# A change to a kernel

A Trainium2 kernel in raw Bass. Each change is traced through the code before it is run; then its result is given, and at the end why.

## The inputs

From the reference program:

~~~python
kernel_name = 'mk_macaron_d2_jaxref_r8_d0eea1'
~~~

The reference program's inputs, by name, type and shape:

~~~text
L0_attn_hidden_states: float32 [16, 512, 128]
L0_attn_Wq: float32 [128, 128]
L0_attn_bq: float32 [128]
L0_attn_Wk: float32 [128, 128]
L0_attn_bk: float32 [128]
L0_attn_Wv: float32 [128, 128]
L0_attn_bv: float32 [128]
L0_attn_Wo: float32 [128, 128]
L0_attn_bo: float32 [128]
L0_attn_ln_w: float32 [128]
L0_attn_ln_b: float32 [128]
L0_ffn_W: float32 [128, 128]
L0_ffn_b: float32 [128]
L0_ffn_V_r: float32 [128, 32]
L0_ffn_C: float32 [128, 32]
L1_attn_Wq: float32 [128, 128]
L1_attn_bq: float32 [128]
L1_attn_Wk: float32 [128, 128]
L1_attn_bk: float32 [128]
L1_attn_Wv: float32 [128, 128]
L1_attn_bv: float32 [128]
L1_attn_Wo: float32 [128, 128]
L1_attn_bo: float32 [128]
L1_attn_src_blocks: int32 [3]
L1_attn_tgt_blocks: int32 [3]
L1_ffn_gate_w: float32 [8, 128]
L1_ffn_w1: float32 [8, 128, 128]
L1_ffn_w2: float32 [8, 128, 128]
L1_ffn_w3: float32 [8, 128, 128]
L1_ffn_w1s: float32 [1, 128, 128]
L1_ffn_w2s: float32 [1, 128, 128]
L1_ffn_w3s: float32 [1, 128, 128]
~~~

## The kernel

This version passes the check below. Parts that the changes do not touch are left out, as marked.

~~~python
from contextlib import ExitStack
import numpy as np
import concourse.bass as bass
from concourse import mybir
F32 = mybir.dt.float32
F32R = mybir.dt.float32r
I32 = mybir.dt.int32
U32 = mybir.dt.uint32
ALU = mybir.AluOpType
ACT = mybir.ActivationFunctionType
AX_X = mybir.AxisListType.X
P = 128
NB = 16
S = 512
TC = S // P
NH = 16
HD = P // NH
NG = 4
ROWS = 32
NE = 8
PAIRS = 5
MASK_BLOCK = 64
NJ = S // MASK_BLOCK
TOKENS_OF_BLOCK = MASK_BLOCK // NH
EPS = 1e-5
RSQRT_GUESS = float(0x5F3759DF)
B_RING = 0
RING = 4
B_UT = 4
B_TP = 5
B_SIDE = 6
ADD0 = 3 * HD
def signals(nc, ctx, prefix, names):
    return {n: ctx.enter_context(nc.semaphore(f"{prefix}_{n}")) for n in names.split()}
W_FIRST = 2 * NG
WINDOWS = 3 * NG
MAX_AT = {2: (0, 0), 3: (0, 1), 4: (0, 2), 5: (0, 3),
          6: (1, 0), 7: (1, 1), 8: (1, 2), 9: (1, 3)}
SLOTS = 16
QUADS = 3
AT_PV, AT_SUMS, AT_TURN, AT_DIVIDE, AT_STATE, AT_QUERY = 1, 2, 3, 4, 7, 8
AT_ROWS_IN, AT_ROWS, AT_ROWS_OUT = 0, 10, 11
SPLIT = 6
WEIGHTS = (1.0, 0.95)
LN_STEPS = 4
INV_STEPS = 6
GATE_STEPS = 5
STACK_STEPS = 3
class Side:
    def __init__(self, steps):
        self.steps, self.credit, self.reached = steps, 0.0, set()
    def step(self):
        mark = next(self.steps, DONE)
        if mark:
            self.reached.add(mark)
    def slot(self, weight, held):
        self.credit += weight
        while self.credit >= 1:
            self.credit -= 1
            if not (held and HOLD in self.reached):
                self.step()
    def run_to(self, mark):
        while not {mark, DONE} & self.reached:
            self.step()
SECOND_MADE, HOLD, DONE = "second made", "hold", "done"
def idle(n):
    for _ in range(n):
        yield
def weight(w):
    return WEIGHTS[w in MAX_AT]
FFN_SIGNALS = "ln_ready xt_psum xt_ready y_ready xb_ready y_added"
MOE_SIGNALS = ("ln_ready xt_psum xt_ready logits_ready shifted exped gates_ready gu_ready tanh_ready "
               "h_ready ht_ready ht_copied down_ready added")
PRE_SIGNALS = ("x1_ready ln_ready xt_psum xt_ready qkv_psum v_ready hi_ready extra_ready dup_ready lo_ready "
               "op_psum op_act op_dve res_ready")
OUT_SIGNALS = "ot_psum ot_ready y_ready"
WIN_SIGNALS = ("st_ready exp_done pv_done ut_copied sm_ready sm_read tp_full tp_read state_ready qt_ready "
               "mx_ready qm_ready o0_ready")
class Plan:
    def __init__(self, parts):
        self.active = [w for w in range(WINDOWS) if ("first" if w < W_FIRST else "second") in parts]
        self.maxes = [w for w in MAX_AT if ("first", "second")[MAX_AT[w][0]] in parts]
        self.ring = []
        for w in range(WINDOWS):
            for u in range(SLOTS):
                if w in self.active:
                    self.ring.append(("st", w, u))
                if w in self.maxes:
                    self.ring.append(("sm", w, u))
        self.place = {unit: i for i, unit in enumerate(self.ring)}
    def rank(self, w):
        return sum(v < w for v in self.active)
    def max_rank(self, w):
        return sum(v < w for v in self.maxes)
    def number(self, unit):
        kind, w, i = unit
        return SLOTS * (self.rank(w) if kind == "st" else self.max_rank(w)) + i
    def bank(self, unit):
        return B_RING + self.place[unit] % RING
    def last_in_bank(self, unit):
        i = self.place[unit]
        return self.ring[i - RING] if i >= RING else None
def build(nc, x, ffn_wT, ffn_vT, ffn_cT, ffn_b, wqkv0, bqkv0, wo0, bo0, lnw, lnb,
          wqkv1, bqkv1, wo1, bo1, src, tgt, gateT, w13, w2, ident, consts, out):
    with ExitStack() as ctx:
        def sb(name, shape, dt=F32):
            return ctx.enter_context(nc.sbuf_tensor(name, shape, dt))
        ps = ctx.enter_context(nc.psum_tensor("ps", [P, 8, 512], F32))
        id_sb = sb("id_sb", [P, P])
# ... lines 110 to 121 left out
        w13_sb = sb("w13_sb", [P, (NE + 1) * 2 * P])
        w2_sb = sb("w2_sb", [P, NE + 1, P])
# ... lines 124 to 131 left out
        R = sb("R", [P, TC, P])
        xn = sb("xn", [P, TC, P])
        xT = sb("xT", [P, S])
        O = [sb(f"O{i}", [P, TC, P]) for i in range(2)]
        stats = sb("stats", [P, TC, 6])
# ... lines 137 to 140 left out
        stack = sb("stack", [P, TC * NH, ROWS])
        qstack = sb("qstack", [P, TC * NG, ROWS])
        extra = sb("extra", [P, 4, NJ])
        kpad = [sb(f"kpad{i}", [P, NH, S], F32R) for i in range(2)]
        qT = [sb(f"qT{i}", [P, NG * S], F32R) for i in range(2)]
        v_sb = [sb(f"v_sb{i}", [P, TC, NH, ROWS]) for i in range(2)]
        vT_all = sb("vT_all", [P, NG * S])
        qkv = vT_all[:, 0:TC * 2 * P].rearrange("p (c x) -> p c x", c=TC)
        squares = vT_all[:, TC * 2 * P:2 * TC * 2 * P].rearrange("p (c x) -> p c x", c=TC)
        probs = sb("probs", [P, QUADS, NG, S])
        uts = sb("uts", [P, S])
        mx = sb("mx", [P, TC * NG, ROWS])
        negmax = sb("negmax", [P, TC, NG])
        rden = sb("rden", [P, TC * NG])
        st8 = sb("st8", [P, TC * NG, HD])
        th = [sb(f"th{i}", [P, 2 * P]) for i in range(2)]
        hb = [sb(f"hb{i}", [P, 2 * P]) for i in range(2)]
        hT = [sb(f"hT{i}", [P, 2 * P]) for i in range(2)]
        lmax = sb("lmax", [P, TC])
        el = sb("el", [P, TC, NE])
        pr = sb("pr", [P, TC, NE])
        top = sb("top", [P, TC, 8])
        idx = sb("idx", [P, TC, 8], U32)
        idxf = sb("idxf", [P, TC, 8])
        first = sb("first", [P, TC, NE])
        second = sb("second", [P, TC, NE])
        gate = sb("gate", [P, TC, NE + 1])
        gate_half = sb("gate_half", [P, TC, NE + 1])
        gate_sq = sb("gate_sq", [P, TC, NE + 1])
        loaded = ctx.enter_context(nc.semaphore("loaded"))
        zeroed = ctx.enter_context(nc.semaphore("zeroed"))
        prep = ctx.enter_context(nc.semaphore("prep"))
        weff_psum = ctx.enter_context(nc.semaphore("weff_psum"))
        loads = [
            (id_sb[:], ident), (con[:], consts), (weff[:], ffn_wT), (vT[:], ffn_vT), (cT[:], ffn_cT),
            (wqkv[0][:], wqkv0), (wqkv[1][:], wqkv1), (wo[0][:], wo0), (wo[1][:], wo1),
            (lnw_sb[:], lnw), (lnb_sb[:], lnb), (gate_sb[:], gateT), (w13_sb[:], w13), (w2_sb[:], w2),
            (bqkv[0][:], bqkv0.partition_broadcast(P)), (bqkv[1][:], bqkv1.partition_broadcast(P)),
            (bo[0][:], bo0.partition_broadcast(P)), (bo[1][:], bo1.partition_broadcast(P)),
# ... lines 180 to 182 left out
        with nc.Block() as setup:
            @setup.sync
            def _(sp):
                for dst, source in loads:
                    sp.dma_start(dst, source).then_inc(loaded, 16)
                sp.wait_ge(loaded, 16 * len(loads))
            @setup.gpsimd
            def _(pool):
                zero = [extra[:], kpad[0][:].bitcast(F32), kpad[1][:].bitcast(F32), v_sb[0][:], qstack[:], mx[:],
                        gate[:], x_next[:], x_a[:], x_b[:], O[0][:], O[1][:]]
                for t in zero:
                    nc.gpsimd.memset(t, 0.0).then_inc(zeroed, 1)
                pool.wait_ge(zeroed, len(zero))
                nc.gpsimd.memset(extra[:, 0, 0:1], 1.0).then_inc(zeroed, 1)
                nc.gpsimd.memset(v_sb[0][:, :, :, HD:HD + 1], 1.0).then_inc(zeroed, 1)
                nc.gpsimd.memset(gate[:, :, NE:NE + 1], 1.0).then_inc(zeroed, 1)
            @setup.tensor
            def _(pe):
                pe.wait_ge(loaded, 16 * len(loads))
                nc.tensor.matmul(ps[:, B_SIDE, 0:P], vT[:], cT[:], start=True, stop=True).then_inc(weff_psum, 1)
            @setup.vector
            def _(dve):
                n = [0]
                def link(ins):
                    n[0] += 1
                    ins.then_inc(prep, 1)
                    dve.wait_ge(prep, n[0])
                dve.wait_ge(loaded, 16 * len(loads))
                dve.wait_ge(weff_psum, 1)
                link(nc.vector.tensor_tensor(weff[:], ps[:, B_SIDE, 0:P], weff[:], ALU.add))
# ... lines 213 to 219 left out
                for r in range(3):
                    link(nc.vector.tensor_scalar(hit[:, r, :], con[:, 2 * NJ:3 * NJ], pairs_f[:, 1, r:r + 1], None,
                                                 ALU.is_equal))
                    link(nc.vector.tensor_scalar(pairs_f[:, 0, r:r + 1], pairs_f[:, 0, r:r + 1], own, None,
                                                 ALU.is_equal))
                    link(nc.vector.tensor_scalar(hit[:, r, :], hit[:, r, :], pairs_f[:, 0, r:r + 1], None, ALU.mult))
                    link(nc.vector.tensor_tensor(maskb[:], con[:, 0:NJ] if r == 0 else maskb[:], hit[:, r, :],
                                                 ALU.max))
                link(nc.vector.tensor_scalar(maskb[:], maskb[:], -1.0, 1e9, ALU.add, ALU.mult))
                dve.wait_ge(zeroed, 1)
                link(nc.vector.tensor_copy(extra[:, 2, :], con[:, NJ:2 * NJ]))
                link(nc.vector.tensor_copy(extra[:, 3, :], maskb[:]))
        pool_moved = ctx.enter_context(nc.semaphore("pool_moved"))
        x_loaded = ctx.enter_context(nc.semaphore("x_loaded"))
        stored = ctx.enter_context(nc.semaphore("stored"))
        dve_step = ctx.enter_context(nc.semaphore("dve_step"))
        pool_step = ctx.enter_context(nc.semaphore("pool_step"))
        ffn = [signals(nc, ctx, f"ffn{k}", FFN_SIGNALS) for k in range(2)]
        moe = [signals(nc, ctx, f"moe{k}", MOE_SIGNALS) for k in range(2)]
        pre = [signals(nc, ctx, f"pre{k}", PRE_SIGNALS) for k in range(2)]
        res = [signals(nc, ctx, f"out{k}", OUT_SIGNALS) for k in range(2)]
        win = signals(nc, ctx, "win", WIN_SIGNALS)
        turn_seen = ctx.enter_context(nc.semaphore("turn_seen"))
        turn_begun = ctx.enter_context(nc.semaphore("turn_begun"))
        turn_end = ctx.enter_context(nc.semaphore("turn_end"))
        turn_go = ctx.enter_context(nc.semaphore("turn_go"))
        cleared = [pool_moved, x_loaded, stored, dve_step, pool_step] + [s for d in ffn + moe + pre + res + [win] for s in d.values()]
        x_dram = x.rearrange("b (c p) d -> b p c d", p=P)
        out_dram = out.rearrange("b (c p) d -> b p c d", p=P)
        KINDS = ("kq", "kqv")
        UNITS = [(tc, ep) for tc in range(TC) for ep in range(PAIRS)]
        def experts_of(ep):
            return 2 if ep < PAIRS - 1 else 1
        def bank_blocks(a, n):
            if a == 0:
                return [stack[:, tc * NH + NG * n:tc * NH + NG * n + NG, :] for tc in range(TC)]
            return [stack[:, NG * c:NG * c + NG, :] for c in range(4 * n, 4 * n + 4)]
        def token_view(a):
            if a == 0:
                return stack[:].rearrange("p (c h) e -> p c h e", c=TC)
            return stack[:].rearrange("p (h c) e -> p c h e", c=TC)
        def all_kinds(a):
            return "".join(NG * k for k in KINDS[a] + "w" * a)
        def copies(a, n, part):
            return all_kinds(a)[n] == "k" or n % 2 == part
        def copied(a, n, part):
            return sum(copies(a, i, part) for i in range(n))
        def operand_copies(a, n, part):
            kind, bank = all_kinds(a)[n], ps[:, B_SIDE + n % 2, :]
            g = n % NG
            by_four = bank.rearrange("p (c x) -> p c x", c=4)
            if kind == "k":
                pairs = []
                for j in range(2 * part, 2 * part + 2):
                    rows = slice(ROWS * j, ROWS * (j + 1))
                    if a == 0:
                        pairs.append((kpad[0][rows, NG * j + g, :], bank[rows, :]))
                    else:
                        dst = kpad[1][rows, NG * j:NG * j + NG, :].rearrange("r h (t c) -> r c (h t)", c=NH)
                        pairs.append((dst[:, 4 * g:4 * g + 4, :], by_four[rows, :, :]))
                return pairs
            if kind == "w":
                return [(v_sb[1][:, :, NG * g:NG * g + NG, :].rearrange("p c j e -> p c (j e)"), by_four)]
            if a == 0:
                return [(qT[0][:, g * S:(g + 1) * S], bank)]
            dst = (qT[1] if kind == "q" else vT_all)[:].rearrange("p (x c) -> p c x", c=NH)
            return [(dst[:, 4 * g:4 * g + 4, :], by_four)]
        FULL = frozenset(("next", "first", "second", "last"))
        def turns(eng, turn):
            turn(-1, frozenset(("next",)))
            turn(0, frozenset(("next", "first")))
            turn(1, FULL - {"last"})
            with eng.Fori(2, NB) as b:
                turn(b, FULL)
            turn(NB, frozenset(("second", "last")))
            turn(NB + 1, frozenset(("last",)))
# ... lines 296 to 325 left out
        def _(sp):
            def turn(b, parts):
                if "next" in parts:
                    sp.dma_start(x_next[:], x_dram[(b + 1) % NB]).then_inc(x_loaded, 16)
                if "last" in parts:
                    sp.wait_ge(moe[1]["added"], len(UNITS))
                    sp.dma_start(out_dram[b - 2], x_c[:]).then_inc(stored, 16)
                    sp.wait_ge(stored, 16)
                sp.wait_ge(turn_end, (b + 2) * 4)
                sp.sem_inc(turn_seen, 1)
                for s in cleared:
                    sp.sem_clear(s)
                sp.sem_inc(turn_go, 1)
            turns(sp, turn)
        @block.tensor
        def _(pe):
            def turn_chunks(source, bank):
                for tc in range(TC):
                    ins = nc.tensor.transpose(ps[:, bank, tc * P:(tc + 1) * P], source[:, tc, :], id_sb[:])
                return ins
            def project(weight, width, bank):
                for tc in range(TC):
                    ins = nc.tensor.matmul(ps[:, bank, tc * width:(tc + 1) * width], xT[:, tc * P:(tc + 1) * P],
                                           weight, start=True, stop=True)
                return ins
            def dense(k):
                s = ffn[k]
                yield from idle(LN_STEPS)
                pe.wait_ge(s["ln_ready"], TC)
                turn_chunks(xn, B_SIDE).then_inc(s["xt_psum"], 1)
                yield
                pe.wait_ge(s["xt_ready"], 1)
                project(weff[:], P, B_SIDE + 1).then_inc(s["y_ready"], 1)
                yield
                yield
            def output(a):
                s = res[a]
                if a == 0:
                    pe.wait_ge(win["o0_ready"], 1)
                    pe.wait_ge(ffn[0]["y_added"], 1)
                turn_chunks(O[a], B_SIDE).then_inc(s["ot_psum"], 1)
                yield
                pe.wait_ge(s["ot_ready"], 1)
                project(wo[a][:], P, B_SIDE + 1).then_inc(s["y_ready"], 1)
                yield
                yield
            def prelude(a):
                s = pre[a]
                yield from idle((1 if a else 2) * LN_STEPS)
                pe.wait_ge(s["ln_ready"], TC)
                turn_chunks(xn, B_SIDE).then_inc(s["xt_psum"], 1)
                yield
                pe.wait_ge(s["xt_ready"], 1)
                for half in range(2):
                    for tc in range(2 * half, 2 * half + 2):
                        if tc >= 2:
                            pe.wait_ge(s["v_ready"], tc - 1)
                        nc.tensor.matmul(ps[:, B_SIDE + tc % 2, 0:3 * P], xT[:, tc * P:(tc + 1) * P], wqkv[a][:],
                                         start=True, stop=True).then_inc(s["qkv_psum"], 1)
                    yield
                    yield
                if a == 0:
                    yield from idle(INV_STEPS)
                def fill(n, blocks):
                    if n >= 2:
                        pe.wait_ge(s["op_act"], copied(a, n - 1, 0))
                        pe.wait_ge(s["op_dve"], copied(a, n - 1, 1))
                    for i, t in enumerate(blocks):
                        ins = nc.tensor.transpose(ps[:, B_SIDE + n % 2, i * P:(i + 1) * P], t, id_sb[:])
                    ins.then_inc(s["op_psum"], 1)
                for i, kind in enumerate(KINDS[a]):
                    yield from idle(STACK_STEPS)
                    if kind == "v":
                        pe.wait_ge(s["extra_ready"], i + 1)
                        pe.wait_ge(s["lo_ready"], i + 1)
                    else:
                        pe.wait_ge(s["v_ready"], TC)
                        pe.wait_ge(s["lo_ready"], i + 1)
                        pe.wait_ge(s["dup_ready"], i + 1)
                        pe.wait_ge(s["extra_ready"], i + 1)
                    for n in range(NG):
                        fill(NG * i + n, bank_blocks(a, n))
                        if n % 2:
                            yield
                if a == 1:
                    pe.wait_ge(s["op_act"], copied(a, 3 * NG, 0))
                    pe.wait_ge(s["op_dve"], copied(a, 3 * NG, 1))
                    for g in range(NG):
                        fill(3 * NG + g, [vT_all[:, g * S + kc * P:g * S + (kc + 1) * P] for kc in range(TC)])
                        if g % 2:
                            yield
                    pe.wait_ge(s["op_act"], copied(1, 4 * NG, 0))
                    pe.wait_ge(s["op_dve"], copied(1, 4 * NG, 1))
            def experts(k):
                s = moe[k]
                yield from idle(LN_STEPS)
                pe.wait_ge(s["ln_ready"], TC)
                turn_chunks(xn, B_SIDE).then_inc(s["xt_psum"], 1)
                yield
                pe.wait_ge(s["xt_ready"], 1)
                project(gate_sb[:], NE, B_SIDE + 1).then_inc(s["logits_ready"], 1)
                yield from idle(2 + GATE_STEPS)
                pe.wait_ge(s["gates_ready"], 1)
                yield
                for n in range(len(UNITS) + 1):
                    if n:
                        m = n - 1
                        pe.wait_ge(s["h_ready"], m + 1)
                        for i in range(experts_of(UNITS[m][1])):
                            ins = nc.tensor.transpose(ps[:, B_SIDE + m % 2, i * P:(i + 1) * P],
                                                      hb[m % 2][:, i * P:(i + 1) * P], id_sb[:])
                        ins.then_inc(s["ht_ready"], 1)
                    if n < len(UNITS):
                        tc, ep = UNITS[n]
                        cols = 2 * P * experts_of(ep)
                        if n >= 2:
                            pe.wait_ge(s["added"], n - 1)
                        nc.tensor.matmul(ps[:, B_SIDE + n % 2, 0:cols], xT[:, tc * P:(tc + 1) * P],
                                         w13_sb[:, 4 * P * ep:4 * P * ep + cols],
                                         start=True, stop=True).then_inc(s["gu_ready"], 1)
                    yield
                    if n:
                        pe.wait_ge(s["ht_copied"], n)
                        ep = UNITS[m][1]
                        for i in range(experts_of(ep)):
                            ins = nc.tensor.matmul(ps[:, B_SIDE + m % 2, 2 * P:3 * P], hT[m % 2][:, i * P:(i + 1) * P],
                                                   w2_sb[:, 2 * ep + i, :], start=(i == 0),
                                                   stop=(i == experts_of(ep) - 1))
                        ins.then_inc(s["down_ready"], 1)
                    yield
            def tp_fill(plan, blocks):
                if tp_n[0]:
                    pe.wait_ge(win["tp_read"], tp_n[0])
                for i, t in enumerate(blocks):
                    ins = nc.tensor.transpose(ps[:, B_TP, i * P:(i + 1) * P], t, id_sb[:])
                tp_n[0] += 1
                ins.then_inc(win["tp_full"], 1)
            def ring_wait(plan, unit):
                last = plan.last_in_bank(unit)
                if last:
                    pe.wait_ge(win["exp_done" if last[0] == "st" else "sm_read"], plan.number(last) + 1)
            def values(plan, w, kc):
                a, n = int(w >= W_FIRST), TC * plan.rank(w) + kc
                pe.wait_ge(win["exp_done"], NG * (n + 1))
                if kc == 0 and plan.rank(w):
                    pe.wait_ge(win["ut_copied"], plan.rank(w))
                for j in range(NG):
                    ins = nc.tensor.matmul(ps[ROWS * j:ROWS * (j + 1), B_UT, :],
                                           v_sb[a][:, kc, NG * (w % NG) + j, :], probs[:, n % QUADS, j, :],
                                           start=(kc == 0), stop=(kc == TC - 1))
                ins.then_inc(win["pv_done"], 1)
            def slot_work(plan, w, u):
                a = int(w >= W_FIRST)
                g = w % NG
                if w in plan.active:
                    kc, j = u // NG, u % NG
                    if u == 0 and w >= NG:
                        pe.wait_ge(win["qm_ready"], sum(MAX_AT[v] <= (a, g) for v in plan.maxes))
                    ring_wait(plan, ("st", w, u))
                    nc.tensor.matmul(ps[:, plan.bank(("st", w, u)), :], kpad[a][:, NG * j + g, kc * P:(kc + 1) * P],
                                     qT[a][:, g * S:(g + 1) * S], start=True, stop=True).then_inc(win["st_ready"], 1)
                if w in plan.maxes:
                    am, gm = MAX_AT[w]
                    if u == 0 and am == 0:
                        pe.wait_ge(win["qt_ready"], gm + 1)
                    j, tc = u // TC, u % TC
                    ring_wait(plan, ("sm", w, u))
                    nc.tensor.matmul(ps[:, plan.bank(("sm", w, u)), :],
                                     qT[am][:, gm * S + tc * P:gm * S + (tc + 1) * P], kpad[am][:, NG * j + gm, :],
                                     start=True, stop=True).then_inc(win["sm_ready"], 1)
                if u % NG == AT_PV:
                    if u >= NG and w in plan.active:
                        values(plan, w, u // NG - 1)
                    elif u < NG and w - 1 in plan.active:
                        values(plan, w - 1, TC - 1)
                if u == AT_TURN and w - 1 in plan.active:
                    pe.wait_ge(win["ut_copied"], plan.rank(w))
                    tp_fill(plan, [uts[:, tc * P:(tc + 1) * P] for tc in range(TC)])
                if u == AT_STATE and w - 1 in plan.active and w - 1 < NG:
                    pe.wait_ge(win["state_ready"], w)
                    tp_fill(plan, [qstack[:, NG * tc:NG * tc + NG, :] for tc in range(TC)])
                if u == AT_ROWS and w - 1 in plan.maxes:
                    pe.wait_ge(win["mx_ready"], plan.max_rank(w))
                    tp_fill(plan, [mx[:, NG * tc:NG * tc + NG, :] for tc in range(TC)])
            tp_n = [0]
            def turn(b, parts):
                tp_n[0] = 0
                run_turn(parts, slot_work, lambda: None, dense, experts, prelude, output)
                pe.drain().then_inc(turn_end, 1)
                pe.wait_ge(turn_go, b + 2)
                pe.sem_inc(turn_begun, 1)
            turns(pe, turn)
        @block.scalar
        def _(act):
            def copy_T(s, psum="xt_psum", ready="xt_ready"):
                act.wait_ge(s[psum], 1)
                nc.scalar.activation(xT[:], ps[:, B_SIDE, :], ACT.Copy).then_inc(s[ready], 1)
            def dense(k):
                yield from idle(LN_STEPS)
                copy_T(ffn[k])
                yield
                yield
                yield
            def output(a):
                copy_T(res[a], "ot_psum", "ot_ready")
                yield
                yield
                yield
            def prelude(a):
                s = pre[a]
                yield from idle((1 if a else 2) * LN_STEPS)
                if a == 0:
                    act.wait_ge(s["xt_psum"], 1)
                    nc.scalar.activation(xT[:], ps[:, B_SIDE, :], ACT.Identity, bias=lnb_sb[:],
                                         scale=lnw_sb[:]).then_inc(s["xt_ready"], 1)
                else:
                    copy_T(s)
                yield
                yield from idle(4 if a else 4 + INV_STEPS)
                for n, kind in enumerate(all_kinds(a)):
                    if n % NG == 0 and kind != "w":
                        yield from idle(STACK_STEPS)
                    if copies(a, n, 0):
                        act.wait_ge(s["op_psum"], n + 1)
                        for dst, source in operand_copies(a, n, 0):
                            ins = nc.scalar.activation(dst, source, ACT.Copy)
                        ins.then_inc(s["op_act"], 1)
                    if n % 2:
                        yield
            def experts(k):
                s = moe[k]
                yield from idle(LN_STEPS)
                copy_T(s)
                yield from idle(3)
                act.wait_ge(s["shifted"], 1)
                nc.scalar.activation(el[:], el[:], ACT.Exp).then_inc(s["exped"], 1)
                yield from idle(GATE_STEPS)
                act.wait_ge(s["gates_ready"], 1)
                yield
                for n in range(len(UNITS) + 1):
                    if n:
                        m = n - 1
                        cols = P * experts_of(UNITS[m][1])
                        act.wait_ge(s["ht_ready"], m + 1)
                        nc.scalar.activation(hT[m % 2][:, 0:cols], ps[:, B_SIDE + m % 2, 0:cols],
                                             ACT.Copy).then_inc(s["ht_copied"], 1)
                    if n < len(UNITS):
                        tc, ep = UNITS[n]
                        act.wait_ge(s["gu_ready"], n + 1)
                        for i in range(experts_of(ep)):
                            e = 2 * ep + i
                            ins = nc.scalar.activation(th[n % 2][:, i * P:(i + 1) * P],
                                                       ps[:, B_SIDE + n % 2, 2 * P * i:2 * P * i + P],
                                                       ACT.Tanh, scale=gate_half[:, tc, e:e + 1])
                        ins.then_inc(s["tanh_ready"], 1)
                    yield
                    yield
            def slot_work(plan, w, u):
                if w in plan.active:
                    n = SLOTS * plan.rank(w) + u
                    quad = n // NG
                    if u % NG == 0 and quad >= QUADS:
                        act.wait_ge(win["pv_done"], quad - QUADS + 1)
                    act.wait_ge(win["st_ready"], n + 1)
                    nc.scalar.activation(probs[:, quad % QUADS, u % NG, :], ps[:, plan.bank(("st", w, u)), :],
                                         ACT.Exp).then_inc(win["exp_done"], 1)
            def turn(b, parts):
                run_turn(parts, slot_work, lambda: None, dense, experts, prelude, output)
                act.drain().then_inc(turn_end, 1)
                act.wait_ge(turn_go, b + 2)
                act.sem_inc(turn_begun, 1)
            turns(act, turn)
        @block.vector
        def _(dve):
            steps = [0]
            def link(ins):
                steps[0] += 1
                ins.then_inc(dve_step, 1)
                dve.wait_ge(dve_step, steps[0])
            def rsqrt(v, y, t):
                link(nc.vector.tensor_scalar(y.bitcast(I32), v.bitcast(I32), -0.5, RSQRT_GUESS, ALU.mult, ALU.add))
                link(nc.vector.tensor_scalar(v, v, -0.5, None, ALU.mult))
                for i in range(3):
                    if i:
                        yield
                    link(nc.vector.tensor_tensor(t, y, y, ALU.mult))
                    link(nc.vector.tensor_tensor(t, t, v, ALU.mult))
                    link(nc.vector.scalar_tensor_tensor(out=y, in0=t, scalar=1.5, in1=y, op0=ALU.add, op1=ALU.mult))
            def layernorm(src_tile, dst_tile, ready, v, y, t):
                for tc in range(TC):
# ... lines 616 to 623 left out
                for tc in range(TC):
                    nc.vector.tensor_scalar(dst_tile[:, tc, :], src_tile[:, tc, :], mv[:, tc, 0:1], y[:, tc:tc + 1],
                                            ALU.subtract, ALU.mult).then_inc(ready, 1)
                yield
            rs = (rs_v[:, 0:TC], rs_y[:, 0:TC], rs_t[:, 0:TC])
            def add_output(s, X):
                dve.wait_ge(s["y_ready"], 1)
                link(nc.vector.tensor_tensor(X[:].rearrange("p c d -> p (c d)"), ps[:, B_SIDE + 1, :],
                                             X[:].rearrange("p c d -> p (c d)"), ALU.add))
            def dense(k):
                X = (x_next, x_a)[k]
                if k == 0:
                    dve.wait_ge(x_loaded, 16)
                yield from layernorm(X, xn, ffn[k]["ln_ready"], *rs)
                yield
                yield
                dve.wait_ge(ffn[k]["xb_ready"], 1)
                add_output(ffn[k], X)
                dve.sem_inc(ffn[k]["y_added"], 1)
                yield
            def output(a):
                yield
                yield
                add_output(res[a], (x_a, x_c)[a])
                yield
            def prelude(a):
                s = pre[a]
                X = (x_next, x_b)[a]
# ... lines 652 to 658 left out
                for half in range(2):
                    yield
                    for tc in range(2 * half, 2 * half + 2):
# ... lines 662 to 666 left out
                        nc.vector.tensor_tensor(dst, bank[:, 2 * P:3 * P].rearrange("p (h d) -> p h d", d=HD),
                                                bqkv[a][:, 2 * P:3 * P].rearrange("p (h d) -> p h d", d=HD),
                                                ALU.add).then_inc(s["v_ready"], 1)
                    yield
                dve.wait_ge(s["v_ready"], TC)
# ... lines 672 to 711 left out
            def experts(k):
                s = moe[k]
                X = (x_b, x_c)[k]
# ... lines 715 to 717 left out
                dve.wait_ge(s["logits_ready"], 1)
                logits = ps[:, B_SIDE + 1, 0:TC * NE].rearrange("p (c e) -> p c e", e=NE)
                link(nc.vector.tensor_reduce(lmax[:], logits, AX_X, ALU.max))
                nc.vector.tensor_tensor(el[:], logits, lmax[:].unsqueeze(2).to_broadcast([P, TC, NE]),
                                        ALU.subtract).then_inc(s["shifted"], 1)
                yield
                yield
                dve.wait_ge(s["exped"], 1)
                link(nc.vector.tensor_reduce(lmax[:], el[:], AX_X, ALU.add))
                link(nc.vector.reciprocal(lmax[:], lmax[:]))
                link(nc.vector.tensor_tensor(pr[:], el[:], lmax[:].unsqueeze(2).to_broadcast([P, TC, NE]), ALU.mult))
                yield
                for tc in range(TC):
# ... lines 731 to 735 left out
                link(ins)
                link(nc.vector.tensor_copy(idxf[:], idx[:]))
                yield
                numbers = con[:, 2 * NJ:2 * NJ + NE]
                for tc in range(TC):
                    for i, dst in enumerate((first, second)):
                        ins = nc.vector.tensor_scalar(dst[:, tc, :], numbers, idxf[:, tc, i:i + 1], top[:, tc, i:i + 1],
                                                      ALU.is_equal, ALU.mult)
                link(ins)
                yield
                link(nc.vector.tensor_tensor(gate[:, :, 0:NE], first[:], second[:], ALU.add))
                link(nc.vector.tensor_scalar(gate_half[:], gate[:], 0.5, None, ALU.mult))
                nc.vector.tensor_tensor(gate_sq[:], gate_half[:], gate[:], ALU.mult).then_inc(s["gates_ready"], 1)
                dve.wait_ge(s["gates_ready"], 1)
                yield
                for n in range(len(UNITS) + 1):
                    yield
                    if n < len(UNITS):
                        tc, ep = UNITS[n]
                        count = experts_of(ep)
                        gu = ps[:, B_SIDE + n % 2, 0:2 * P * count].rearrange("p (e x) -> p e x", e=count)
                        dve.wait_ge(s["tanh_ready"], n + 1)
                        link(nc.vector.scalar_tensor_tensor(
                            out=th[n % 2][:, 0:P * count].rearrange("p (e x) -> p e x", e=count),
                            in0=th[n % 2][:, 0:P * count].rearrange("p (e x) -> p e x", e=count),
                            scalar=1.0, in1=gu[:, :, 0:P], op0=ALU.add, op1=ALU.mult))
                        for i in range(count):
                            e = 2 * ep + i
                            ins = nc.vector.scalar_tensor_tensor(out=hb[n % 2][:, i * P:(i + 1) * P],
                                                                 in0=th[n % 2][:, i * P:(i + 1) * P],
                                                                 scalar=gate_sq[:, tc, e:e + 1], in1=gu[:, i, P:2 * P],
                                                                 op0=ALU.mult, op1=ALU.mult)
                        ins.then_inc(s["h_ready"], 1)
                    if n:
                        tc = UNITS[n - 1][0]
                        dve.wait_ge(s["down_ready"], n)
                        dve.wait_ge(s["added"], n - 1) if n > 1 else None
                        nc.vector.scalar_tensor_tensor(out=X[:, tc, :], in0=ps[:, B_SIDE + (n - 1) % 2, 2 * P:3 * P],
                                                       scalar=0.5, in1=X[:, tc, :], op0=ALU.mult,
                                                       op1=ALU.add).then_inc(s["added"], 1)
                    if n == len(UNITS):
                        dve.wait_ge(s["added"], n)
                    yield
            bank_tp = ps[:, B_TP, :].rearrange("p (x e) -> p x e", e=ROWS)
            tp_n = [0]
            def tp_wait():
                tp_n[0] += 1
                dve.wait_ge(win["tp_full"], tp_n[0])
            def divide(w):
                g = w % NG
                tp_wait()
                link(nc.vector.reciprocal(rden[:], bank_tp[:, :, HD]))
                inv = rden[:].unsqueeze(2).to_broadcast([P, TC * NG, HD])
                if w < NG:
                    nc.vector.tensor_tensor(st8[:], bank_tp[:, :, 0:HD], inv, ALU.mult).then_inc(win["tp_read"], 1)
                    dve.wait_ge(win["tp_read"], tp_n[0])
                    link(nc.vector.tensor_copy(qstack[:, :, 0:HD].bitcast(F32R), st8[:]))
                    nc.vector.tensor_copy(qstack[:, :, HD:2 * HD], qstack[:, :, 0:HD])
                    nc.vector.tensor_tensor(qstack[:, :, 2 * HD:3 * HD].bitcast(F32R), st8[:], qstack[:, :, 0:HD],
                                            ALU.subtract).then_inc(win["state_ready"], 1)
                    return
                a = int(w >= W_FIRST)
                heads = O[a][:].rearrange("p c (h d) -> p c h d", d=HD)
                heads = heads[:, :, NG * g:NG * g + NG, :] if a == 0 else heads[:, :, g:NH:NG, :]
                nc.vector.tensor_tensor(heads, bank_tp[:, :, 0:HD].rearrange("p (c j) d -> p c j d", c=TC),
                                        inv.rearrange("p (c j) d -> p c j d", c=TC),
                                        ALU.mult).then_inc(win["tp_read"], 1)
                if w == W_FIRST - 1:
                    dve.wait_ge(win["tp_read"], tp_n[0])
                    dve.sem_inc(win["o0_ready"], 1)
            def slot_work(plan, w, u):
                if u == AT_ROWS_IN and w - 1 in plan.maxes:
                    dve.wait_ge(win["sm_read"], SLOTS * plan.max_rank(w))
                    nc.vector.tensor_copy(mx[:, :, ADD0:ROWS],
                                          negmax[:].rearrange("p c j -> p (c j)").unsqueeze(2)
                                          .to_broadcast([P, TC * NG, ROWS - ADD0])).then_inc(win["mx_ready"], 1)
                    dve.wait_ge(win["mx_ready"], plan.max_rank(w))
                if w in plan.maxes:
                    j, tc = u // TC, u % TC
                    unit = ("sm", w, u)
                    dve.wait_ge(win["sm_ready"], plan.number(unit) + 1)
                    nc.vector.tensor_reduce(negmax[:, tc, j:j + 1], ps[:, plan.bank(unit), :], AX_X, ALU.max,
                                            negate=True).then_inc(win["sm_read"], 1)
                if u == AT_SUMS and w - 1 in plan.active:
                    dve.wait_ge(win["pv_done"], TC * plan.rank(w))
                    nc.vector.tensor_copy(uts[:], ps[:, B_UT, :]).then_inc(win["ut_copied"], 1)
                if u == AT_DIVIDE and w - 1 in plan.active:
                    divide(w - 1)
                if u == AT_QUERY and w - 1 in plan.active and w - 1 < NG:
                    tp_wait()
                    nc.vector.tensor_copy(qT[0][:, (w - 1) * S:w * S], ps[:, B_TP, :]).then_inc(win["qt_ready"], 1)
                    dve.wait_ge(win["qt_ready"], w)
                    dve.sem_inc(win["tp_read"], 1)
                if u == AT_ROWS_OUT and w - 1 in plan.maxes:
                    a, g = MAX_AT[w - 1]
                    tp_wait()
                    rows = qT[a][:, g * S:(g + 1) * S]
                    nc.vector.tensor_tensor(rows, ps[:, B_TP, :], rows.bitcast(F32), ALU.add).then_inc(win["qm_ready"], 1)
                    dve.wait_ge(win["qm_ready"], plan.max_rank(w))
                    dve.sem_inc(win["tp_read"], 1)
            def start_second():
                dve.wait_ge(pre[1]["op_act"], copied(1, len(all_kinds(1)), 0))
            def turn(b, parts):
                steps[0] = tp_n[0] = 0
                run_turn(parts, slot_work, start_second, dense, experts, prelude, output)
                dve.drain().then_inc(turn_end, 1)
                dve.wait_ge(turn_go, b + 2)
                dve.sem_inc(turn_begun, 1)
            turns(dve, turn)
        @block.gpsimd
        def _(pool):
            def wide(tile):
                return tile[:].unsqueeze(1).to_broadcast([P, TC, P])
            moved = [0]
            def move(dst, source):
                moved[0] += 1
                nc.gpsimd.tensor_copy(dst[:], source[:]).then_inc(pool_moved, 1)
                pool.wait_ge(pool_moved, moved[0])
            def move_to_last(parts):
                if "last" in parts:
                    pool.wait_ge(stored, 16)
                move(x_c, x_b)
            def dense(k):
                yield from idle(LN_STEPS)
                X = (x_next, x_a)[k]
                pool.wait_ge(ffn[k]["ln_ready"], TC)
                nc.gpsimd.tensor_tensor(X[:], X[:], wide(bffn), ALU.add).then_inc(ffn[k]["xb_ready"], 1)
                yield
                yield
                if k == 1:
                    pool.wait_ge(ffn[1]["y_added"], 1)
                    move(x_b, x_a)
                yield
            def output(a):
                if a == 0 and "second" in now[0]:
                    move_to_last(now[0])
                yield
                yield
                yield
            def experts(k):
                yield from idle(LN_STEPS + 5 + GATE_STEPS + 2 * (len(UNITS) + 1) - 1)
            def prelude(a):
                s = pre[a]
                X = (x_next, x_b)[a]
                yield from idle((1 if a else 2) * LN_STEPS)
                if a == 0:
                    pool.wait_ge(s["x1_ready"], TC)
                    nc.gpsimd.tensor_tensor(X[:], X[:], R[:], ALU.add).then_inc(pool_step, 1)
                    pool.wait_ge(pool_step, 1)
                else:
                    pool.wait_ge(s["ln_ready"], TC)
                nc.gpsimd.tensor_tensor(X[:], X[:], wide(bo[a]), ALU.add).then_inc(s["res_ready"], 1)
                yield
                if a == 0:
                    pool.wait_ge(s["res_ready"], 1)
                    move(x_a, x_next)
                yield from idle(4 if a else 4 + INV_STEPS)
                for i, kind in enumerate(KINDS[a]):
                    if i:
                        pool.wait_ge(s["op_psum"], NG * i)
                    if kind == "v":
                        nc.gpsimd.memset(stack[:, :, HD:HD + 1], 1.0).then_inc(s["extra_ready"], 1)
                    else:
                        columns = extra[:, 2 * a + i, :].unsqueeze(1).to_broadcast([P, TC * NH, NJ])
                        nc.gpsimd.tensor_copy(stack[:, :, ADD0:ROWS], columns).then_inc(s["extra_ready"], 1)
                        off = 2 * HD if kind == "k" else HD
                        pool.wait_ge(s["hi_ready"], i + 1)
                        nc.gpsimd.tensor_copy(stack[:, :, off:off + HD], stack[:, :, 0:HD]).then_inc(s["dup_ready"], 1)
                    yield from idle(STACK_STEPS + 2)
                if a == 1:
                    yield
                    yield
            now = [None]
            def turn(b, parts):
                moved[0], now[0] = 0, parts
                run_turn(parts, lambda plan, w, u: None, lambda: None, dense, experts, prelude, output)
                if "second" in parts and "first" not in parts:
                    move_to_last(parts)
                pool.drain().then_inc(turn_end, 1)
                pool.wait_ge(turn_go, b + 2)
                pool.sem_inc(turn_begun, 1)
            turns(pool, turn)
def kernel(**inputs):
# ... lines 919 to 921 left out
    def cat(*ws):
        return np.ascontiguousarray(np.concatenate(ws, axis=-1))
# ... lines 924 to 930 left out
    consts = np.concatenate([static, own[:, None] == blocks, np.tile(blocks, (P, 1)), own[:, None]], 1)
# ... lines 932 to 947 left out
    args = {k: nc.dram_tensor(f"in_{k}", v.shape, mybir.dt.from_np(v.dtype), kind="ExternalInput").ap()
            for k, v in arrays.items()}
    shape = arrays["x"].shape
    args["out"] = nc.dram_tensor("out_0", shape, F32, kind="ExternalOutput").ap()
# ... lines 952 to 955 left out
~~~

## The check

Each version is built for the chip and then run in the instruction-level simulator with its race detector on. The run must end, and the outputs must be finite and agree with the reference within bounds. A version can fail by a data race, a semaphore race, a deadlock, NaN or inf, wrong values, a read of memory that it has not written, or a refusal by the build. The simulator fills memory that was never written with NaN and refuses most reads of bytes that still belong to an earlier tile.

## Change 1, to the kernel above

~~~diff
--- before.py
+++ after.py
@@ -25,7 +25,8 @@
 EPS = 1e-5
 RSQRT_GUESS = float(0x5F3759DF)
 B_RING = 0
-RING = 4
+RING = 3
+B_THIRD = 3
 B_UT = 4
 B_TP = 5
 B_SIDE = 6
@@ -250,6 +251,8 @@
         UNITS = [(tc, ep) for tc in range(TC) for ep in range(PAIRS)]
         def experts_of(ep):
             return 2 if ep < PAIRS - 1 else 1
+        def unit_bank(n):
+            return ps[:, (B_SIDE, B_SIDE + 1, B_THIRD)[n % 3], :]
         def bank_blocks(a, n):
             if a == 0:
                 return [stack[:, tc * NH + NG * n:tc * NH + NG * n + NG, :] for tc in range(TC)]
@@ -427,31 +430,32 @@
                 yield from idle(2 + GATE_STEPS)
                 pe.wait_ge(s["gates_ready"], 1)
                 yield
-                for n in range(len(UNITS) + 1):
-                    if n:
+                for n in range(len(UNITS) + 2):
+                    if n >= 2:
+                        m = n - 2
+                        pe.wait_ge(s["ht_copied"], m + 1)
+                        ep = UNITS[m][1]
+                        for i in range(experts_of(ep)):
+                            ins = nc.tensor.matmul(unit_bank(m)[:, 2 * P:3 * P], hT[m % 2][:, i * P:(i + 1) * P],
+                                                   w2_sb[:, 2 * ep + i, :], start=(i == 0),
+                                                   stop=(i == experts_of(ep) - 1))
+                        ins.then_inc(s["down_ready"], 1)
+                    if n < len(UNITS):
+                        tc, ep = UNITS[n]
+                        cols = 2 * P * experts_of(ep)
+                        if n >= 3:
+                            pe.wait_ge(s["added"], n - 2)
+                        nc.tensor.matmul(unit_bank(n)[:, 0:cols], xT[:, tc * P:(tc + 1) * P],
+                                         w13_sb[:, 4 * P * ep:4 * P * ep + cols],
+                                         start=True, stop=True).then_inc(s["gu_ready"], 1)
+                    yield
+                    if 1 <= n <= len(UNITS):
                         m = n - 1
                         pe.wait_ge(s["h_ready"], m + 1)
                         for i in range(experts_of(UNITS[m][1])):
-                            ins = nc.tensor.transpose(ps[:, B_SIDE + m % 2, i * P:(i + 1) * P],
+                            ins = nc.tensor.transpose(unit_bank(m)[:, i * P:(i + 1) * P],
                                                       hb[m % 2][:, i * P:(i + 1) * P], id_sb[:])
                         ins.then_inc(s["ht_ready"], 1)
-                    if n < len(UNITS):
-                        tc, ep = UNITS[n]
-                        cols = 2 * P * experts_of(ep)
-                        if n >= 2:
-                            pe.wait_ge(s["added"], n - 1)
-                        nc.tensor.matmul(ps[:, B_SIDE + n % 2, 0:cols], xT[:, tc * P:(tc + 1) * P],
-                                         w13_sb[:, 4 * P * ep:4 * P * ep + cols],
-                                         start=True, stop=True).then_inc(s["gu_ready"], 1)
-                    yield
-                    if n:
-                        pe.wait_ge(s["ht_copied"], n)
-                        ep = UNITS[m][1]
-                        for i in range(experts_of(ep)):
-                            ins = nc.tensor.matmul(ps[:, B_SIDE + m % 2, 2 * P:3 * P], hT[m % 2][:, i * P:(i + 1) * P],
-                                                   w2_sb[:, 2 * ep + i, :], start=(i == 0),
-                                                   stop=(i == experts_of(ep) - 1))
-                        ins.then_inc(s["down_ready"], 1)
                     yield
             def tp_fill(plan, blocks):
                 if tp_n[0]:
@@ -562,23 +566,23 @@
                 yield from idle(GATE_STEPS)
                 act.wait_ge(s["gates_ready"], 1)
                 yield
-                for n in range(len(UNITS) + 1):
-                    if n:
-                        m = n - 1
-                        cols = P * experts_of(UNITS[m][1])
-                        act.wait_ge(s["ht_ready"], m + 1)
-                        nc.scalar.activation(hT[m % 2][:, 0:cols], ps[:, B_SIDE + m % 2, 0:cols],
-                                             ACT.Copy).then_inc(s["ht_copied"], 1)
+                for n in range(len(UNITS) + 2):
                     if n < len(UNITS):
                         tc, ep = UNITS[n]
                         act.wait_ge(s["gu_ready"], n + 1)
                         for i in range(experts_of(ep)):
                             e = 2 * ep + i
                             ins = nc.scalar.activation(th[n % 2][:, i * P:(i + 1) * P],
-                                                       ps[:, B_SIDE + n % 2, 2 * P * i:2 * P * i + P],
+                                                       unit_bank(n)[:, 2 * P * i:2 * P * i + P],
                                                        ACT.Tanh, scale=gate_half[:, tc, e:e + 1])
                         ins.then_inc(s["tanh_ready"], 1)
                     yield
+                    if 1 <= n <= len(UNITS):
+                        m = n - 1
+                        cols = P * experts_of(UNITS[m][1])
+                        act.wait_ge(s["ht_ready"], m + 1)
+                        nc.scalar.activation(hT[m % 2][:, 0:cols], unit_bank(m)[:, 0:cols],
+                                             ACT.Copy).then_inc(s["ht_copied"], 1)
                     yield
             def slot_work(plan, w, u):
                 if w in plan.active:
@@ -748,12 +752,21 @@
                 nc.vector.tensor_tensor(gate_sq[:], gate_half[:], gate[:], ALU.mult).then_inc(s["gates_ready"], 1)
                 dve.wait_ge(s["gates_ready"], 1)
                 yield
-                for n in range(len(UNITS) + 1):
-                    yield
+                for n in range(len(UNITS) + 2):
+                    yield
+                    if n >= 2:
+                        m = n - 2
+                        tc = UNITS[m][0]
+                        dve.wait_ge(s["down_ready"], m + 1)
+                        if m:
+                            dve.wait_ge(s["added"], m)
+                        nc.vector.scalar_tensor_tensor(out=X[:, tc, :], in0=unit_bank(m)[:, 2 * P:3 * P], scalar=0.5,
+                                                       in1=X[:, tc, :], op0=ALU.mult,
+                                                       op1=ALU.add).then_inc(s["added"], 1)
                     if n < len(UNITS):
                         tc, ep = UNITS[n]
                         count = experts_of(ep)
-                        gu = ps[:, B_SIDE + n % 2, 0:2 * P * count].rearrange("p (e x) -> p e x", e=count)
+                        gu = unit_bank(n)[:, 0:2 * P * count].rearrange("p (e x) -> p e x", e=count)
                         dve.wait_ge(s["tanh_ready"], n + 1)
                         link(nc.vector.scalar_tensor_tensor(
                             out=th[n % 2][:, 0:P * count].rearrange("p (e x) -> p e x", e=count),
@@ -766,15 +779,8 @@
                                                                  scalar=gate_sq[:, tc, e:e + 1], in1=gu[:, i, P:2 * P],
                                                                  op0=ALU.mult, op1=ALU.mult)
                         ins.then_inc(s["h_ready"], 1)
-                    if n:
-                        tc = UNITS[n - 1][0]
-                        dve.wait_ge(s["down_ready"], n)
-                        dve.wait_ge(s["added"], n - 1) if n > 1 else None
-                        nc.vector.scalar_tensor_tensor(out=X[:, tc, :], in0=ps[:, B_SIDE + (n - 1) % 2, 2 * P:3 * P],
-                                                       scalar=0.5, in1=X[:, tc, :], op0=ALU.mult,
-                                                       op1=ALU.add).then_inc(s["added"], 1)
-                    if n == len(UNITS):
-                        dve.wait_ge(s["added"], n)
+                    if n == len(UNITS) + 1:
+                        dve.wait_ge(s["added"], len(UNITS))
                     yield
             bank_tp = ps[:, B_TP, :].rearrange("p (x e) -> p x e", e=ROWS)
             tp_n = [0]
@@ -873,7 +879,7 @@
                 yield
                 yield
             def experts(k):
-                yield from idle(LN_STEPS + 5 + GATE_STEPS + 2 * (len(UNITS) + 1) - 1)
+                yield from idle(LN_STEPS + 5 + GATE_STEPS + 2 * (len(UNITS) + 2) - 1)
             def prelude(a):
                 s = pre[a]
                 X = (x_next, x_b)[a]
~~~

### Trace

1. Hunks in order.
 - Constants: `RING` 4 to 3, new `B_THIRD = 3`. The ring uses PSUM banks 0-2; bank 3 is freed.
 - `unit_bank(n)`: bank 6, 7 or 3 by `n % 3`.
 - PE `experts`: 22 trips. First half: down of unit n-2, then gate/up (gu) of n. Second half: transposes of n-1. The wait becomes `added >= n - 2` from n = 3.
 - ACT `experts`: 22 trips. First half Tanh of n, second half copy of n-1 to `hT`.
 - DVE `experts`: 22 trips. After the first yield, the add of n-2, then the h work of n. Final wait at n = 21.
 - Pool `experts`: idle count with `len(UNITS) + 2`.

2. Do the yields still agree? PE: 4 + 1 + 7 + 1 + 44 = 57. ACT: 4, then idle 3, idle 5 and one yield, 13 in all, plus 44 = 57. Pool: 4 + 5 + 5 + 44 - 1 = 57. DVE has two yields per trip as well, and its preamble is partly left out but unchanged. All four printed loops grew by one trip of two yields, so step numbering stays aligned.

3. Ring with three banks: `bank` is `place % RING`, `last_in_bank` is `ring[i - RING]`, both from the one constant. In a window with both kinds, the st of slot u has i = 2u locally. Its predecessor is i-3 = 2u-3, the sm of slot u-2. The sm of slot u, i = 2u+1, follows the st of slot u-1. `ring_wait` picks `exp_done` or `sm_read` by the predecessor's kind, at `number(last) + 1`. So the mixed parity is handled: a bank that alternates between ACT and DVE readers is reused only after the true last reader. Place 0, 1, 2 return None, and place 3 waits for place 0.

4. Can the shorter ring close a cycle? PE in slot u needs readers of slot u-1 or earlier. ACT's Exp of slot u-1 needs `st_ready` issued in slot u-1 and, at a quad start, `pv_done`. For quad q (slot 4q) that value comes from quad q-3, whose `values` is issued at slot 4(q-2)+1 = 4q-7, well before. DVE's `sm_read` of slot u-1 needs `sm_ready` of slot u-1. DVE's sums at slot 1 need the `pv_done` that PE issues in slot 1, after waiting only for slot 0 readers. In sm-only windows 6 and 7 of the draining turn the distance is three slots. No wait points forward.

5. Side steps, trip n halves A and B.
 - PE A: down(n-2) needs `ht_copied >= n-1`, from ACT B of trip n-1. gu(n) needs `added >= n-2`, whose last increment, unit n-3, is in DVE B of trip n-1.
 - PE B: transpose(n-1) needs `h_ready >= n`, from DVE B of trip n-1.
 - ACT A needs gu(n) from PE A; ACT B needs transpose(n-1) from PE B.
 - DVE B needs down(n-2) from PE A and tanh(n) from ACT A.
 PE never needs another engine's same trip, ACT needs only PE's, DVE needs PE's and ACT's. `run_turn` is left out, but several steps taken at once keep this order. No cycle appears.

6. First trips. n=0: gu(0) in bank 6, tanh(0), h(0). n=1: gu(1) in bank 7, tanh(1), transpose(0), copy(0), h(1). n=2: down(0), gu(2) in bank 3, tanh(2), transpose(1), copy(1), add(0), h(2). n=3: down(1), `added >= 1` covers add(0), gu(3) in bank 6. Middle n=10: `added >= 8` covers units 0-7; gu(10) is in bank 7, last held by unit 7. Last gu, n=19: `added >= 17` covers unit 16, bank 7. n=20: down(18), transpose(19), add(18). n=21: down(19) waits `ht_copied >= 20`, add(19), wait 20.

7. Is there a bank conflict within a unit? Tanh precedes h by `tanh_ready`; h precedes the transposes by `h_ready`; the transposes precede the copy by `ht_ready`; the copy precedes down by `ht_copied`; down precedes the add by `down_ready`; the add precedes the next user by `added`. While DVE adds n-2, PE may touch only banks of n-1 and n, and gu(n+1), which shares n-2's bank, waits for `added >= n-1`, that is for unit n-2. The Trainium skill's PSUM page makes any two engines in one bank × quadrant a collision; these chains separate them.

8. Accumulation: down starts with `start=(i == 0)` and its second matmul follows directly in the same bank, so no clear falls between. The PSUM page says the clear removes bits, not data. Columns 256:384 may hold gu values of the second expert, but h has consumed them before the transposes. For a one-expert unit the first write of those columns overwrites.

9. `hb[n % 2]`: can h(n) overwrite before transpose(n-2) has read? DVE first waits `down_ready >= n-1`. down(n-2) is issued after transpose(n-2) on PE, and the Trainium skill's TensorE page says matmuls complete in program order. Closed because add(n-2) now stands before h(n).

10. `th[n % 2]`: tanh(n) overwrites what h(n-2) reads. ACT passed `ht_ready >= n-1` in trip n-1 B, and that transpose waited for `h_ready >= n-1`. For n=2 this is copy(0) in trip 1. Ordered.

11. `hT[(n-1) % 2]`: copy(n-1) follows `ht_ready >= n`, raised by transpose(n-1), which PE issues after down(n-3) of trip n-1. In-order completion closes it.

12. Add chain on `X`: `if m: wait added >= m` orders each add after the previous one, and the wait for 20 stands before DVE leaves. SP's `moe[1]["added"]` target of `len(UNITS)` is still reached, exactly 20 increments.

13. Boundaries. Could bank 3 be touched by two experts stages at once? PE's first unit waits for that stage's `gates_ready`, which DVE raises after the preceding stage's final wait. At turn ends PE, ACT, DVE and Pool drain and meet at `turn_end`. Bank 7's logits are read before `gates_ready`, so gu(1) is safe. A following dense or prelude fills bank 6 only after `ln_ready`, raised after the add wait. The order in which `run_turn` chains stages is left out; units 18 and 19 still end in banks 6 and 7, as formerly, so that boundary keeps its banks.

14. Legality: bank 3 matmul outputs are at most 512 fp32 wide, one bank. ACT and DVE access PSUM, Pool gains no PSUM operand, and each DVE op has one PSUM input. Every read of bank 3 follows its gu matmul, including add's columns written by down.

15. Weighing: no fault is found. The riskiest new access is gu(n) into the bank of unit n-3, closed by `pe.wait_ge(s["added"], n - 2)`. Next is the reuse of `hb`, closed by the `down_ready` wait before h(n). The remaining doubt is the unprinted scheduling in `run_turn`, which takes two more steps per experts stage. The forecast is that the version passes.

Verdict before the run: it passes the check (chance of passing: 90 in 100).

### Result

The version passed the check.

## Why change 1 passed

A near version failed with a data race:

~~~text
PsumBankConflict: PSUM bank conflict (core 0): Activation READ(ps) and the earlier PE WRITE(ps) both use PSUM bank 6, partitions 0-31, and nothing orders them: the earlier instruction is PE instruction #534 and engine Activation is only synchronized with PE instructions through #532.
Prior Instruction I-1649 :  PE Matmult out=[dt.float32@ps_set+3328:[[4096, 128], [1, 256]]] in=[dt.float32@w13_sb_set+256:[[2304, 128], [1, 256]], dt.float32@xT_set:[[512, 128], [1, 128]]] start_tensor_calc=True stop_tensor_calc=True tile_size=(128, 128) tile_position=(0, 0)  update:S[moe0_gu_ready]++1
[cut]
~~~

From that version to this one (the hunks that bear on the fault; 4 others are left out):

~~~diff
--- before.py
+++ after.py
@@ -25,5 +26,6 @@
 RSQRT_GUESS = float(0x5F3759DF)
 B_RING = 0
-RING = 4
+RING = 3
+B_THIRD = 3
 B_UT = 4
 B_TP = 5
@@ -247,7 +249,9 @@
         out_dram = out.rearrange("b (c p) d -> b p c d", p=P)
         KINDS = ("kq", "kqv")
-        UNITS = [(tc, e) for tc in range(TC) for e in range(NE + 1)]
-        def unit_psum(n):
-            return ps[:, B_SIDE + n % 4 // 2, 2 * P * (n % 2):2 * P * (n % 2 + 1)]
+        UNITS = [(tc, ep) for tc in range(TC) for ep in range(PAIRS)]
+        def experts_of(ep):
+            return 2 if ep < PAIRS - 1 else 1
+        def unit_bank(n):
+            return ps[:, (B_SIDE, B_SIDE + 1, B_THIRD)[n % 3], :]
         def bank_blocks(a, n):
             if a == 0:
@@ -427,20 +431,30 @@
                 pe.wait_ge(s["gates_ready"], 1)
                 yield
-                for n in range(len(UNITS) + 3):
-                    if n >= 3:
-                        m = n - 3
+                for n in range(len(UNITS) + 2):
+                    if n >= 2:
+                        m = n - 2
                         pe.wait_ge(s["ht_copied"], m + 1)
-                        nc.tensor.matmul(unit_psum(m)[:, P:2 * P], hT[m % 2][:], w2_sb[:, UNITS[m][1], :],
-                                         start=True, stop=True).then_inc(s["down_ready"], 1)
-                    if 2 <= n < len(UNITS) + 2:
-                        m = n - 2
+                        ep = UNITS[m][1]
+                        for i in range(experts_of(ep)):
+                            ins = nc.tensor.matmul(unit_bank(m)[:, 2 * P:3 * P], hT[m % 2][:, i * P:(i + 1) * P],
+                                                   w2_sb[:, 2 * ep + i, :], start=(i == 0),
+                                                   stop=(i == experts_of(ep) - 1))
+                        ins.then_inc(s["down_ready"], 1)
+                    if n < len(UNITS):
+                        tc, ep = UNITS[n]
+                        cols = 2 * P * experts_of(ep)
+                        if n >= 3:
+                            pe.wait_ge(s["added"], n - 2)
+                        nc.tensor.matmul(unit_bank(n)[:, 0:cols], xT[:, tc * P:(tc + 1) * P],
+                                         w13_sb[:, 4 * P * ep:4 * P * ep + cols],
+                                         start=True, stop=True).then_inc(s["gu_ready"], 1)
+                    yield
+                    if 1 <= n <= len(UNITS):
+                        m = n - 1
                         pe.wait_ge(s["h_ready"], m + 1)
-                        nc.tensor.transpose(unit_psum(m)[:, 0:P], hb[m % 2][:], id_sb[:]).then_inc(s["ht_ready"], 1)
-                    if n < len(UNITS):
-                        tc, e = UNITS[n]
-                        if n >= 4:
-                            pe.wait_ge(s["added"], n - 3)
-                        nc.tensor.matmul(unit_psum(n), xT[:, tc * P:(tc + 1) * P], w13_sb[:, 2 * P * e:2 * P * (e + 1)],
-                                         start=True, stop=True).then_inc(s["gu_ready"], 1)
+                        for i in range(experts_of(UNITS[m][1])):
+                            ins = nc.tensor.transpose(unit_bank(m)[:, i * P:(i + 1) * P],
+                                                      hb[m % 2][:, i * P:(i + 1) * P], id_sb[:])
+                        ins.then_inc(s["ht_ready"], 1)
                     yield
             def tp_fill(plan, blocks):
@@ -553,14 +567,21 @@
                 act.wait_ge(s["gates_ready"], 1)
                 yield
-                for n in range(len(UNITS) + 3):
-                    if 2 <= n < len(UNITS) + 2:
-                        m = n - 2
+                for n in range(len(UNITS) + 2):
+                    if n < len(UNITS):
+                        tc, ep = UNITS[n]
+                        act.wait_ge(s["gu_ready"], n + 1)
+                        for i in range(experts_of(ep)):
+                            e = 2 * ep + i
+                            ins = nc.scalar.activation(th[n % 2][:, i * P:(i + 1) * P],
+                                                       unit_bank(n)[:, 2 * P * i:2 * P * i + P],
+                                                       ACT.Tanh, scale=gate_half[:, tc, e:e + 1])
+                        ins.then_inc(s["tanh_ready"], 1)
+                    yield
+                    if 1 <= n <= len(UNITS):
+                        m = n - 1
+                        cols = P * experts_of(UNITS[m][1])
                         act.wait_ge(s["ht_ready"], m + 1)
-                        nc.scalar.activation(hT[m % 2][:], unit_psum(m)[:, 0:P], ACT.Copy).then_inc(s["ht_copied"], 1)
-                    if n < len(UNITS):
-                        tc, e = UNITS[n]
-                        act.wait_ge(s["gu_ready"], n + 1)
-                        nc.scalar.activation(th[n % 2][:], unit_psum(n)[:, 0:P], ACT.Tanh,
-                                             scale=gate_half[:, tc, e:e + 1]).then_inc(s["tanh_ready"], 1)
+                        nc.scalar.activation(hT[m % 2][:, 0:cols], unit_bank(m)[:, 0:cols],
+                                             ACT.Copy).then_inc(s["ht_copied"], 1)
                     yield
             def slot_work(plan, w, u):
~~~

The easiest break is a PSUM bank shared by units in flight. Here `unit_bank(n)` gives each unit a whole bank, 6, 7 or 3 by `n % 3`, and PE re-enters a bank only after `pe.wait_ge(s["added"], n - 2)`. That value means unit n-3, the bank's last holder, has been added. `RING = 3` keeps the attention ring in banks 0-2, so bank 3 is free. Inside a unit, `tanh_ready`, `h_ready`, `ht_ready`, `ht_copied` and `down_ready` order the engines.

The near version put two units in one bank: `B_SIDE + n % 4 // 2`, half by `n % 2`. Its message names a PE write at `ps_set+3328`, which is 6 * 512 + 256, from `w13_sb_set+256`, updating `moe0_gu_ready`: gate/up of unit 1 in the second half of bank 6. The Activation read is likely the Tanh of unit 0 in the first half, which waits only for `gu_ready` 1. Engine Activation was synchronized through #532, not #534. Disjoint columns do not help: the message's rule, and the Trainium skill's on PSUM collisions, go by bank and partitions. Now unit 1 writes bank 7 while unit 0 is read in bank 6.

The trace in hindsight. The forecast was right. Steps 6 and 7 decided it: distinct banks for three consecutive units, and `added` before reuse; steps 3 and 4 cover the shorter ring. Two statements, both in step 4, are false. It puts DVE's sums at slot 1, but `AT_SUMS` is 2: the copy to `uts` runs in slot 2, after the `pv_done` that PE issues in slot 1, so the wait still points backward. It also says that in slot 1 PE issues `pv_done` "after waiting only for slot 0 readers". `values(plan, w - 1, TC - 1)` also waits for `exp_done` up to the previous window's last unit, and in a window with no maxes, following another such window, slot 1's ring predecessor is slot 14 of the previous window. Both are earlier work, so the no-cycle conclusion stands. Steps 5 and 13 rested partly on the left-out `run_turn`; the pass settles in the simulator that its order brings no deadlock or race here. It settles nothing about the chip, where this version was not run.

To carry over. When a software pipeline is deepened over PSUM, map each unit in flight to its physical bank, not its columns, and check that the wait before a bank's reuse names the last reader of the unit that held it.
